# A change to a kernel

A Trainium2 kernel in Tile. Each change is traced through the code before it is run; then its result is given, and at the end why.

## The inputs

From the reference program:

~~~python
kernel_name = 'mk_adj_preln_d2_adj_1024_c7a37e'
def setup_inputs(seed: int = 0):
    np.random.seed(seed)
    _w = jnp.asarray
    def _rec_inputs():
        import jax
        import jax.numpy as jnp
        _gk = jax.random.key(seed)
        x = 7.22e-05 + 1 * jax.random.normal(jax.random.fold_in(_gk, 1), (2708, 1024), jnp.float32)
        _w = (1.0 + jnp.arange(2708, dtype=jnp.float32)) ** -0.5
        _w = _w / _w.mean()
        _pij = jnp.clip(0.0118168 * _w[:, None] * _w[None, :], 0.0, 1.0)
        _a = jax.random.uniform(jax.random.fold_in(_gk, 2), (2708, 2708)) < _pij
        adj = _a.astype(jnp.int32)
        return x, adj
    x, adj = _rec_inputs()
    def _L0_gnn_setup():
        import jax, jax.numpy as jnp
        import numpy as np
        N, D, O = (8192, 1024, 1024)
        key = jax.random.key(seed)
        ks = jax.random.split(key, 6)
        s = 1.0 / np.sqrt(D)
        x = jax.random.normal(ks[0], (N, D), dtype=jnp.float32)
        adj = jax.random.randint(ks[1], (N, N), 0, 2, dtype=jnp.int32)
        Wf = jax.random.normal(ks[2], (D, D), dtype=jnp.float32) * s
        Wg = jax.random.normal(ks[3], (D, D), dtype=jnp.float32) * s
        W = jax.random.normal(ks[4], (D, O), dtype=jnp.float32) * s
        bf = jnp.zeros((D,), dtype=jnp.float32)
        bg = jnp.zeros((D,), dtype=jnp.float32)
        bW = jnp.zeros((O,), dtype=jnp.float32)
        return {'x': x, 'adj': adj, 'Wf': Wf, 'bf': bf, 'Wg': Wg, 'bg': bg, 'W': W, 'bW': bW}
    _L0_gnn_all = _L0_gnn_setup()
    _L0_gnn_in = {k: v for k, v in _L0_gnn_all.items() if k in ('Wf', 'bf', 'Wg', 'bg', 'W', 'bW', )}
    del _L0_gnn_all
    def _L1_gnn_setup():
        import jax, jax.numpy as jnp
        import numpy as np
        N = 8192
        F_IN = 1024
        F_OUT = 1024
        ALPHA = 0.2
        NEG_INF = -9000000000000000.0
        key = jax.random.key(seed)
        k0, k1, k2, k3, k4 = jax.random.split(key, 5)
        input = jax.random.normal(k0, (N, F_IN), dtype=jnp.float32)
        W = jax.random.normal(k1, (F_IN, F_OUT), dtype=jnp.float32) * np.sqrt(2.0 / (F_IN + F_OUT)).astype(np.float32)
        a1 = jax.random.normal(k2, (F_OUT, 1), dtype=jnp.float32) * 0.05
        a2 = jax.random.normal(k3, (F_OUT, 1), dtype=jnp.float32) * 0.05
        adj = jax.random.randint(k4, (N, N), 0, 2, dtype=jnp.int32)
        return {'input': input, 'adj': adj, 'W': W, 'a1': a1, 'a2': a2}
    _L1_gnn_all = _L1_gnn_setup()
    _L1_gnn_in = {k: v for k, v in _L1_gnn_all.items() if k in ('W', 'a1', 'a2', )}
    del _L1_gnn_all
    return {
        "x": x,
        "adj": adj,
        "L0_gnn_Wf": _L0_gnn_in["Wf"],
        "L0_gnn_bf": _L0_gnn_in["bf"],
        "L0_gnn_Wg": _L0_gnn_in["Wg"],
        "L0_gnn_bg": _L0_gnn_in["bg"],
        "L0_gnn_W": _L0_gnn_in["W"],
        "L0_gnn_bW": _L0_gnn_in["bW"],
        "L1_gnn_W": _L1_gnn_in["W"],
        "L1_gnn_a1": _L1_gnn_in["a1"],
        "L1_gnn_a2": _L1_gnn_in["a2"],
    }
~~~

## The kernel

This version passes the check below. Parts that the changes do not touch are left out, as marked.

~~~python
from contextlib import ExitStack
import concourse.bass as bass
import concourse.tile as tile
from concourse import mybir
from concourse.masks import make_identity
from concourse._compat import with_exitstack
FP = mybir.dt.float32
BF = mybir.dt.bfloat16
I32 = mybir.dt.int32
AF = mybir.ActivationFunctionType
OP = mybir.AluOpType
AX = mybir.AxisListType
# ... lines 13 to 15 left out
P = 128
W = 512
B32 = 32
M1, M5, M6, M7, M3, M2, M4 = range(7)
BY_SCORES = (M1, M6, M5, M2, M7, M3, M4)
# ... lines 21 to 31 left out
        self.tc, self.nc, self.hold = tc, tc.nc, ()
# ... lines 33 to 51 left out
):
    nc = InOrder(tc)
    N, D = x.shape
    NC = D // P
    NH = NC // 2
    NP = N // W
    NM = P // 2
    NY = N - NP * W - P
    assert NP == 5 and 0 < NY <= B32 and NY % 2 == 0
    width = [W + NM, W + NM, W + NY, W, W]
    base = [sum(width[:p]) for p in range(NP)]
    F = W // P
    MONO, TINY = F * NP, F * NP + 1
    NT = TINY + 1
# ... lines 66 to 69 left out
    places.append([(slice(0, NM), base[0] + W), (slice(NM, P), base[1] + W)])
    places.append([(slice(B32 * g, B32 * g + NY), base[2] + W) for g in range(P // B32)])
    pieces = [[(t, P) for t in full(p)] + ([(MONO, NM), (MONO, NM), (TINY, NY)][p:p + 1] if p < 3 else [])
              for p in range(NP)]
    first_col = [sum(len(q) for q in pieces[:p]) for p in range(NP)]
    NCOL = sum(len(q) for q in pieces)
    HALF = first_col[1] + F
    col_of = {t: first_col[p] + i for p in reversed(range(NP)) for i, (t, _) in enumerate(pieces[p])}
    pairs = [(t, t + 1) for t in range(0, MONO, 2)]
    NQ = len(pairs)
    pair_of = {t: (t // 2, t % 2) for t in range(MONO)}
    LEFT = NQ
    units = pairs + [(MONO, TINY)]
# ... lines 83 to 91 stand in the diff
    dram = ctx.enter_context(tc.tile_pool(name="dram", bufs=1, space=bass.MemoryType.DRAM))
    def slot(name, shape=(P, WX), dt=FP):
        return slots.tile(list(shape), dt, tag="slot", name=name)
    def stream(name, shape=(P, D), dt=FP):
        return strm.tile(list(shape), dt, tag="strm", name=name)
    def in_16(o, i):
        n = o.shape[0]
        k = n // 16 * 16
        return [(o, i)] if n in (k, 1) or not k or i.shape[0] != n else [(o[:k], i[:k]), (o[k:], i[k:])]
    def load(o, i):
        for a, b in in_16(o, i):
            tc.keep_in_program_order(nc.sync.dma_start(a, b))
    def store(o, i):
        for a, b in in_16(o, i):
            nc.gpsimd.dma_start(a, b)
    def bank(name, shape=(P, W), dt=FP):
        return psum.tile(list(shape), dt, tag="bank", name=name)
    def both(name):
        return [gts.tile([P, NH * WX], FP, tag=f"gt{e}", name=f"{name}{e}") for e in range(2)]
    hs_d = [dram.tile([P, 8, NH, P], FP, name=f"hs_d{q}") for q in range(NQ)]
    NK = NQ // 2
    WH = W // 2
    hr_d = [dram.tile([P, 7, 2, 2, NK, WH], FP, name=f"hr{l}_d") for l in range(2)]
    hs2_d = [dram.tile([P, 7, 4, NK, WH], FP, name=f"hs2{l}_d") for l in range(2)]
    def rows_at(l, m, q):
        return hr_d[l][:, m, :, q % 2, q // 2]
    def as_blocks(t):
        return t.rearrange("p m (h c) -> p m h c", h=2) if len(t.shape) == 3 else t.rearrange("p (h c) -> p h c", h=2)
    hsl_d = dram.tile([P, 2, NH, P], FP, name="hsl_d")
    hgl_d = [dram.tile([P, 2, W + P], FP, name=f"hgl{l}_d") for l in range(2)]
    md_d = dram.tile([P, 7, NH, W], FP, name="md_d")
    wt_d = [dram.tile([P, 4, NH, W], FP, name=f"wt{l}_d") for l in range(2)]
    mk_d = [dram.tile([P, NQ + 1, 2, width[p]], BF, name=f"mk_d{p}") for p in range(NP)]
    r_d = [dram.tile([1, WX], FP, name=f"r_d{p}") for p in range(NP)]
    x1_d = [dram.tile([P if t < TINY else NY, D], FP, name=f"x1_d{t}") for t in range(NT)]
    ident = consts.tile([P, P], FP, name="ident")
    make_identity(nc, ident)
    eps = consts.tile([P, 1], FP, name="eps")
    nc.vector.memset(eps, EPS)
    ones = consts.tile([P, P], FP, name="ones")
    nc.vector.memset(ones, 1.0)
    tinyT = consts.tile([P, 2, NH, B32], FP, name="tinyT")
    carry = consts.tile([P, 2, NH, P], FP, name="carry")
    flip = [0]
    def copy(o, i):
        flip[0] ^= 1
        (nc.vector.tensor_copy if flip[0] else nc.scalar.copy)(o, i)
    later, credit = [], [0.0]
    ahead = [5]
    def put(us, go, fetch=None, takes_psum=False, ready=None):
        later.append([us, fetch, go, takes_psum, ready])
    def one():
        for it in later[:ahead[0]]:
            if it[1]:
                it[1]()
                it[1] = None
        us, _, go = later.pop(0)[:3]
        go()
        return us
    def behind(us, psum_free=False):
        credit[0] = min(credit[0] + us, 2 * us)
        while later and credit[0] > 0 and (psum_free or not later[0][3]) and (not later[0][4] or later[0][4]()):
            credit[0] -= one()
    def flush():
        while later:
            one()
    wab = [consts.tile([P, D], FP, name=f"wab{k}") for k in range(2)]
    def row_to_all(v, t):
        load(t, bass.AP(tensor=v.tensor, offset=v.offset, ap=[[0, P], [1, D]]))
        return t
    junk = consts.tile([P, W], BF, name="junk")
    def dot(o, a, b, more=0.0):
# ... lines 164 to 172 left out
    def spread(o, cols):
        at = 0
# ... lines 175 to 183 left out
    def columns_to_row(row, p, col):
        k = len(pieces[p])
        nc.gpsimd.dma_start(row[0:1, :W].rearrange("o (i p) -> p (o i)", p=P), col[:, :F])
        if k > F:
            n = pieces[p][F][1]
            nc.gpsimd.dma_start(row[0:1, W:W + n].rearrange("o n -> n o"), col[:n, F:k])
    def row_on_all(o, row, p, by=load):
        by(o[:, :width[p]], row[0:1, :width[p]].to_broadcast([P, width[p]]))
    def add(o, a, b):
        nc.vector.tensor_tensor(o, a, b, OP.add)
    def sub(o, a, b):
        nc.vector.tensor_tensor(o, a, b, OP.subtract)
# ... lines 196 to 216 left out
    def normalize(t, into=None):
        n = t[0].shape[0]
        if id(t) not in of_rows:
            moments(t)
        mv, rs = of_rows.pop(id(t))
        nc.vector.reciprocal(rs[:n, :1], rs[:n, :1])
        nc.vector.tensor_scalar(rs[:n, 1:], mv[:n, :1], rs[:n, :1], -1.0, op0=OP.mult, op1=OP.mult)
        for e in range(2):
            nc.scalar.activation((into or t)[e], t[e], AF.Relu, bias=rs[:n, 1:], scale=rs[:n, :1])
    def left_h(l, hm, ht):
        for e in range(2):
            store(hgl_d[l][:, e, :W], hm[e])
            for d in range(NH):
                g = slice(B32 * d, B32 * (d + 1))
                store(hgl_d[l][g, e, W:], ht[e][g, d * P:(d + 1) * P])
    def pair_h(l, q, ha, hb):
        n = P
        on = nc.vector
        if q >= NQ - F // 2:
            s1, s2, s3, s4 = (slot(f"g{i}")[:, :W] for i in range(4))
            for m, h in ((M1, ha[0]), (M2, hb[0]), (M4, hb[1])):
                store(rows_at(l, m, q), as_blocks(h))
            on.tensor_tensor(s1, ha[1], hb[1], OP.add)
            on.tensor_tensor(s2, s1, ha[0], OP.subtract)
            for m, h in ((M5, s1), (M6, s2)):
                store(rows_at(l, m, q), as_blocks(h))
            def rest():
                on.tensor_tensor(s4, hb[0], s2, OP.subtract)
                on.tensor_tensor(s3, ha[0], ha[1], OP.subtract)
                for m, h in ((M3, s4), (M7, s3)):
                    store(rows_at(l, m, q), as_blocks(h))
# ... lines 248 to 262 left out
    def sums_h():
# ... lines 264 to 271 left out
        def second(q, two):
            (a0, a1), (b0, b1) = ((t[:, 0], t[:, 1]) for t in two)
            sub(a0, b1, a0)
            sub(b0, b0, a0)
            store(rows_at(0, slice(M6, M7 + 1), q), as_blocks(two[0]))
            store(rows_at(0, M3, q), as_blocks(b0))
            store(rows_at(0, M5, q), as_blocks(b1))
            summed[0] += 1
        for q in range(NQ):
            two = []
            put(1.4, lambda q=q, two=two: first(q, two), lambda q=q, two=two: fetch(q, two))
            put(1.4, lambda q=q, two=two: second(q, two))
    BY_QUARTERS = (M2, M6, M7, M3, M4)
    made_quarters = {}
    def put_quarters(l, m, k):
        two = []
        def fetch():
            two.append(stream("hq", (P, 4, WH)))
            load(two[0], hr_d[l][:, m, :, :, k].rearrange("p h f c -> p (h f) c"))
        def go():
            a11, a12, a21, a22 = (two[0][:, i] for i in range(4))
            o = stream("hq2", (P, 4, WH))
            s1, s2, s3, s4 = (o[:, i] for i in range(4))
            add(s1, a21, a22)
            sub(s2, s1, a11)
            sub(s3, a11, a21)
            sub(s4, a12, s2)
            store(hs2_d[l][:, m, :, k], o)
            made_quarters[l, m] = made_quarters.get((l, m), 0) + 1
        put(1.7, go, fetch)
    def quarters_until(l, m):
        while made_quarters.get((l, m), 0) < NK:
            one()
# ... lines 305 to 307 left out
    r_ = consts.tile([P, NCOL], FP, name="r")
# ... lines 309 to 311 left out
        xs, hT = {}, {}
# ... lines 313 to 432 left out
        ps = bank("M_ps")
# ... lines 434 to 451 left out
    first_h = both("hT")
# ... lines 453 to 460 left out
    nc.hold = ("vector", "scalar")
# ... lines 462 to 486 left out
    while not turned_tiles.issuperset(t for t, _ in pieces[0]):
        one()
    picks = []
    for name, gs in (("pick_lo", (0, 1)), ("pick_hi", (0, 2, 3))):
        t = consts.tile([P, P], FP, name=name)
        cols = lambda g: ident[:, B32 * g:B32 * (g + 1)]
# ... lines 493 to 499 left out
    def accumulate(left, right, K, h, order, then, evict, name, prepare={}, rate=0.0, by_k=False, more={}, room=()):
        acc = {}
        at = {M1: "x", M2: "x", M5: "y", M3: "y", M6: "z", M7: "z", M4: "v" if by_k else "z"}
        for m in order:
            start = at[m] not in acc
            if start:
                acc[at[m]] = [bank(f"{name}{at[m]}{d}") for d in range(NH)]
            ps = [t[:, :h] for t in acc[at[m]]]
            whole = K - TAIL
            for k, d in ([(k, d) for k in range(whole) for d in range(NH)] + [(k, d) for d in range(NH) for k in range(whole, K)]
                         if by_k else [(k, d) for d in range(NH) for k in range(K)]):
                nc.tensor.matmul(ps[d], left(m, k, d), right(m, k), start=(start and k == 0), stop=(k == K - 1),
                                 skip_group_check=True)
                if by_k and d == NH - 1 and k < whole and (k % 3 == 2 or k == whole - 1):
                    behind(rate)
                if by_k and d == NH - 1 and k == K // 2 and (m, k) in more:
                    more[m, k]()
                if by_k and d == NH - 1 and k == whole - 1 and m in more:
                    more[m](ps)
                if k == K - 1:
                    evict[m](d, ps[d])
                    if not by_k:
                        behind(rate, m in room)
            if by_k:
                behind(rate)
            if m in prepare:
                prepare[m]()
            if m in then:
                then[m]()
    def in_pairs(name):
        return [slot(f"{name}_{g}", (P, 2, HX)) for g in range(2)]
# ... lines 531 to 561 stand in the diff
        L = {}
        def left(m, k, d):
            if m not in L:
                L.clear()
                if p == 0:
                    L[m] = [m_left.pop((m, k)) for k in range(NH)]
                else:
                    two = [stream(f"md{m}", (P, 2, W)) for _ in range(2)]
                    for g in range(2):
                        load(two[g], md_d[:, m, 2 * g:2 * g + 2, :])
# ... lines 572 to 579 stand in the diff
            for g in range(2):
                i = lambda t: t[g][:, :, :h]
                if m == M3:
                    sub(i(B[M5]), i(u2), i(B[M1]))
                elif m == M7:
                    sub(i(B[M6]), i(B[M3]), i(B[M5]))
                    sub(i(B[M7]), i(B[M3]), i(u2))
                else:
                    sub(i(B[M4]), i(B[M2]), i(B[M6]))
        ub = lambda d: u[:, d:d + 1]
        evict = {M1: lambda d, ps: nc.scalar.copy(part(m1, d), ps),
                 M5: lambda d, ps: add(part(m15, d), ps, part(m1, d)),
                 M2: lambda d, ps: nc.scalar.activation(part(B[M1], d), ps, AF.Identity, bias=ub(d)),
# ... lines 593 to 596 left out
        accumulate(left, right, NH, h, (M1, M2, M5, M6, M3, M7, M4), then, evict, "q",
                   {M1: second, M2: fourth, M3: lambda: sides(M3), M7: lambda: sides(M7), M4: lambda: sides(M4)},
                   rate=1.2 if p == 0 else 1.5, room=(M1, M2, M7, M4) if p == 0 else ())
# ... lines 600 to 648 left out
    def first_masks(p, step):
        fetch, convert, turn = makers[p]
        if step == 0:
            fetch(0)
            fetch(1)
        elif step == 1:
            convert(0)
        else:
            turn(0, 0)
            turn(0, 1)
# ... lines 659 to 667 left out
        for i, (_, n) in enumerate(pieces[p]):
# ... lines 669 to 675 left out
        for i, (_, n) in enumerate(pieces[p]):
            nc.vector.tensor_reduce(m[:n, i:i + 1], turned[i], AX.X, OP.max)
        return m
    def inverse_sums(p, acc):
        w = width[p]
        r = slot("rr")
        for o in range(0, w, w // 2):
            ps = bank("sum_ps")[:, :w // 2]
            nc.tensor.matmul(ps, ones, acc[:, o:o + w // 2], start=True, stop=True)
            nc.vector.reciprocal(r[:, o:o + w // 2], ps)
        return r
    exps, LAG = [0], 2
    def sums_until(n):
        while summed[0] < n:
            one()
    def exps_until(n):
        while exps[0] < n:
            one()
# ... lines 694 to 699 left out
    def aggregate(l, p, S, sm, then={}, rate=3.0):
# ... lines 701 to 703 left out
        lo, hi = slice(0, h), slice(h, w)
        T1 = [slot("T1", (P, 2, HX)) for _ in range((NQ + 1) // 2)]
        t1 = lambda q: T1[q // 2][:, q % 2, :h]
        wa_ = lambda q: S[pairs[q][0]]
        wb_ = lambda q: S[pairs[q][1]]
# ... lines 709 to 711 left out
        def second():
            exps_until(2 * NQ + 2 + LAG)
            for q in range(NQ):
                sub(wa_(q)[:, hi], wb_(q)[:, hi], wa_(q)[:, hi])
            for q in range(NQ):
                sub(wa_(q)[:, lo], wb_(q)[:, hi], t1(q))
        def fourth():
            for q in range(NQ):
                sub(wb_(q)[:, lo], wb_(q)[:, lo], wa_(q)[:, lo])
        hc = {}
        def left(m, q, d):
            k, f_ = q // 2, q % 2
            if (m, k) not in hc:
                hc[m, k] = stream("hc", (P, 4, WH))
                load(hc[m, k], hr_d[l][:, m, :, :, k].rearrange("p h f c -> p (h f) c"))
            return hc[m, k][:, d // 2 * 2 + f_, d % 2 * P:(d % 2 + 1) * P]
        def left_over(ps, e, s, start=False):
            two = stream("hl", (P, W + P))
            load(two, hgl_d[l][:, e])
            for d in range(NH):
                nc.tensor.matmul(ps[d], two[:, d * P:(d + 1) * P], S[MONO][:, s], start=start, stop=False,
                                 skip_group_check=True)
            for d in range(NH):
                g = slice(B32 * d, B32 * d + NY)
                nc.tensor.matmul(ps[d], two[g, W:], S[TINY][g, s], start=False, stop=start, skip_group_check=True)
        def into_m15():
            ps = [bank(f"gw{d}")[:, :h] for d in range(NH)]
            left_over(ps, 1, hi, True)
            for d in range(NH):
                add(get("m15", d), ps[d], get("m15", d))
        def right(m, q):
            if m == M5:
                return t1(q)
            s = wa_(q) if m in (M1, M6, M7) else wb_(q)
            return s[:, hi if m in (M3, M7) else lo]
        G = [None, None]
        tmp = {}
        part = lambda t, d: t[d // 2][:, d % 2, :h]
        def g(e, d, s):
            if G[0] is None:
                G[:] = both("gT")
            return G[e].rearrange("p (c i) -> p c i", c=NH)[:, d, s]
        def get(name, d):
            if name not in tmp:
                tmp[name] = in_pairs(name)
            return part(tmp[name], d)
# ... lines 758 to 764 left out
        order, prepare = (M1, M5, M2, M6, M3, M7, M4), {M5: second, M2: fourth}
        if first:
            order, prepare = (M1, M2, M4, M5, M6, M3, M7), {M1: second, M2: fourth}
            evict[M4] = lambda d, ps: add(get("m14", d), ps, get("m1", d))
            evict[M7] = lambda d, ps: (add(g(1, d, hi), ps, get("m15", d)), add(g(1, d, lo), ps, get("m14", d)))
        inverse = []
        of = lambda e, s: G[e].rearrange("p (c i) -> p c i", c=NH)[:, :, s]
        by = lambda s, k: inverse[0][:, s].rearrange("p (o i) -> p o i", o=1).to_broadcast([P, NH, k])
        def scale():
            for e, s, k in ((0, slice(0, w), w), (1, hi, h)):
                nc.gpsimd.tensor_tensor(of(e, s), of(e, s), by(s, k), OP.mult)
        accumulate(left, right, NQ, h, order, then, evict, "g",
                   {**prepare, M3: lambda: inverse.append(inverse_sums(p, sm)), M7: scale}, rate=rate,
                   by_k=True, more={M2: lambda ps: left_over(ps, 0, lo), M3: lambda ps: left_over(ps, 0, hi),
# ... lines 779 to 784 stand in the diff
        t1 = slot("wT1")[:, :W]
        sub(t1, b12, b11)
        sub(b12, b22, b12)
        sub(b22, b22, t1)
        sub(b21, b21, b22)
        for i, s in enumerate((t1, b22, b12, b21)):
            store(wt_d[l][:, i, k, :], s)
    def load_W(l, m):
        ts = [stream("w", (P, 2, W)) for _ in range(2)]
        for g, t in enumerate(ts):
            if m in (M1, M2, M3):
                r, c = (2 * g * P, 0) if m == M1 else ((2 * g + NH) * P, 0 if m == M2 else W)
# ... lines 797 to 800 left out
    def project(l, p, G, finish, then={}, by_pair=False, rate=2.0):
# ... lines 802 to 823 left out
        def for_other(m, w_):
# ... lines 825 to 828 left out
            for k in range(NH):
                if other == MONO:
                    nc.tensor.matmul(ps, carry[:, e, k], w_[k], start=(start and k == 0), stop=(k == NH - 1),
                                     skip_group_check=True)
# ... lines 833 to 845 left out
        for j, group in enumerate([[t] for t in todo] if by_pair else [todo]):
            acc, tmp = {}, {}
            left = lefts.pop(j)
            for m in order:
# ... lines 850 to 853 left out
                for i, (ta, tb, _, _) in enumerate(group):
# ... lines 855 to 857 left out
                    for k in range(NH):
                        nc.tensor.matmul(ps, left[i][m][:, k, :], w_[k], start=(start and k == 0), stop=(k == NH - 1),
                                         skip_group_check=True)
# ... lines 861 to 881 left out
                    behind(rate)
                if other and m in (M1, M2, M5, M3):
                    for_other(m, w_)
                if m in then:
                    then.pop(m)()
                if by_pair and m == M6 and j + 1 < len(todo):
                    lefts[j + 1] = [left_of(*todo[j + 1])]
    wa = consts.tile([P, 2, NC], FP, name="wa")
    f = [consts.tile([P, n], FP, name=f"f{k}") for k, n in enumerate((NCOL, NT))]
    f2s = consts.tile([P, NT], FP, name="f2s")
    for k in range(2):
# ... lines 893 to 898 stand in the diff
                    row_to_all(a, wab[k2])
                ab.extend(halves(t) for t in wab)
            rows[l, k] = [load_rows(w_in[l], c, "w_rows") for c in (k, k + NH)]
        def go(l, k):
            two = rows.pop((l, k))
            if l == 1:
                for i, c in enumerate((k, k + NH)):
# ... lines 906 to 914 stand in the diff
    known = set()
    mx = [None] * NP
    def once(q, k):
        return NY if units[q][k] == TINY else P
    def raise_max(p, q, k, mk):
        w, n = width[p], once(q, k)
        if mx[p] is None:
            mx[p] = slot(f"mx{p}")
            nc.gpsimd.memset(mx[p], -2 * BIG)
        t = units[q][k]
        nc.vector.scalar_tensor_tensor(mx[p][:n, :w], mk[:n], f[1][:n, t:t + 1], mx[p][:n, :w], op0=OP.add, op1=OP.max)
# ... lines 926 to 930 left out
    def scores(p, B):
        w = width[p]
        h = w // 2
        lo, hi = slice(0, h), slice(h, w)
# ... lines 935 to 941 left out
        S = [None] * NT
        rates = (0.6, 1.0, 0.65, 0.65, 0.65)
        lefts = {}
        def product(q, m, ps, start):
            n, i = P, BY_SCORES.index(m)
            if i % 2 == 0:
                t = stream("As", (P, 2, NH, P))
                lefts[q] = t
                k = min(2, 7 - i)
                load(t[:, :k].rearrange("p m c j -> p (m c j)"),
                     hs_d[q][:, i:i + k].rearrange("p m c j -> p (m c j)"))
            for c in range(NH):
                nc.tensor.matmul(ps[:n, :h], lefts[q][:, i % 2, c, :n], B[m][c // 2][:, c % 2, :h],
                                 start=(start and c == 0), stop=(c == NH - 1), skip_group_check=True)
# ... lines 956 to 971 left out
        nc.hold = ("vector",)
        left_over = None
# ... lines 974 to 1011 left out
        sm, st = slot("Sa"), slot("Sb")
        S[MONO], S[TINY] = sm, st
        X, Y, Z = (bank(f"s{k}") for k in "xyz")
# ... lines 1015 to 1036 left out
        for s, pick in zip((lo, hi), picks):
            V = bank("sv")
# ... lines 1039 to 1043 left out
        nc.hold = ()
        return S, acc
    def softmax(p, S, m):
        w = width[p]
        mb, sm = slot("mb"), slot("sm")
# ... lines 1049 to 1063 left out
        return sm
    def shifts1(p, between=None):
        k, t0 = len(pieces[p]), first_col[p]
        top = column_max(p, mx[p], between)[:, :k]
        f1 = f[0][:, t0:t0 + k]
        z, m, c, d = (stats.tile([P, 5], FP, name=nm)[:, :k] for nm in ("z", "m1", "none", "m2"))
        nc.vector.tensor_add(z, f1, top)
        nc.vector.tensor_scalar(c, top, -BIG / 2, None, op0=OP.is_ge)
        nc.vector.tensor_scalar(d, top, -BIG / 2, -BIG, op0=OP.is_lt, op1=OP.mult)
        nc.vector.scalar_tensor_tensor(m, z, ALPHA, z, op0=OP.mult, op1=OP.max)
        nc.vector.tensor_mul(m, m, c)
        nc.vector.tensor_add(m, m, d)
# ... lines 1076 to 1082 stand in the diff
            c = t if k else col_of[t]
            dot(f[k][:, c:c + 1], done_rows[t], halves(wab[k]))
            if k == 1:
                nc.vector.tensor_scalar(f2s[:, t:t + 1], f[1][:, t:t + 1], ALPHA, None, op0=OP.mult)
            elif t == MONO:
                nc.gpsimd.dma_start(f[0][:NM, HALF:HALF + 1], f[0][NM:, c:c + 1])
        q, k = pair_of.get(t, (LEFT, t - MONO))
        mine = units[q]
        whole = all(s in done_rows for s in mine)
        if panel_of[t] == NP - 1:
            done_rows[t] = row_halves("h_last")
            normalize(xt, done_rows[t])
# ... lines 1095 to 1101 left out
            else:
                raise_later.pop()()
                dots(1)
                raise_it()
                put(1.6, lambda: dots(0))
                rest = []
                make = lambda: rest.append(pair_h(1, q, *(done_rows[s] for s in pairs[q])))
                if q == NQ - 1:
                    got["zm"] = shifts1(0, make)
                else:
                    make()
# ... lines 1113 to 1118 stand in the diff
            for p in range(NP):
                if generated[p] > q:
                    put_max(p, q)
        put(1.5, lambda: moments(xt))
        put(0.5, lambda: normalize(xt))
        put(1.6, lambda: dots(0))
        put(1.6, lambda: dots(1))
        if whole and q == LEFT:
            put(0.0, lambda: left_h(1, *(done_rows[s] for s in mine)))
            put(0.0, met)
# ... lines 1129 to 1134 stand in the diff
        return [t[:, e] for e in range(2)]
    def bias_of_W(o, n, k):
        return bass.AP(tensor=bw.tensor, offset=bw.offset + o, ap=[[0, n], [1, k]])
    def finish0(p):
        xs, seen = {}, {}
        def start(ts):
            for t in ts:
                if p == NP - 1:
                    first_mask[t] = load_mask(0, *pair_of[t])
                if t == TINY:
# ... lines 1145 to 1177 left out
    got = {}
    generated = [0] * NP
    before, spreaded = {}, []
    def scores_before():
        w = width[0]
        f1b = slot("f1b")
        def go(q, mk):
            n, t = P, pairs[q][0]
            before[t] = slot("P")
            s = before[t][:n, :w]
            nc.scalar.activation(s, f1b[:n, :w], AF.Identity, bias=f2s[:n, t:t + 1], scale=ALPHA)
            nc.vector.scalar_tensor_tensor(s, f1b[:n, :w], f[1][:n, t:t + 1], s, op0=OP.add, op1=OP.max)
            add(s, s, mk[0][:n, :w])
        spread(f1b, columns_of(0, f[0][:, first_col[0]:]))
        for q in range(NQ):
            if panel_of[pairs[q][0]] < NP - 1 and panel_of[pairs[q][1]] < NP - 1:
                mk = []
                put(1.8, lambda q=q, mk=mk: go(q, mk), lambda q=q, mk=mk: mk.append(load_mask(0, q, 0)))
    def take_max(p):
        got["m"] = column_max(p, got["acc"])
    def take_softmax(p):
        got["sm"] = softmax(p, got["S"], got["m"])
    B = project_q(0, {M1: lambda: first_masks(0, 0), M2: lambda: first_masks(0, 1), M7: lambda: first_masks(0, 2)})
    G = {}
    for p in range(NP):
        got["S"], got["acc"] = scores(p, B)
        generated[p] = NQ + 1
# ... lines 1205 to 1237 stand in the diff
        w = width[p]
        ub, vb1, sm = slot("ub"), slot("vb1"), slot("sm")
        def spreads():
            spread(ub, columns_of(p, z))
            spread(vb1, columns_of(p, m))
        if p == 0:
            mb = slot("mb")
            spread(mb, columns_of(p, shift))
        else:
            spreads()
        S = [None] * NT
# ... lines 1249 to 1280 left out
    def finish1(p):
# ... lines 1282 to 1293 left out
        def go(t, e, c):
# ... lines 1295 to 1297 left out
            if t == TINY:
                for ps, to in by_quarters(out, places[t][0][1], e):
                    store(to, xs[t][e][ps])
                return
            for ps, r in places[t]:
                store(out[r:r + ps.stop - ps.start, e * W:(e + 1) * W], xs[t][e][ps])
        return start, None, go
    def take_shifts(p):
        flush()
        got["zm"] = shifts1(p)
    def take_weights(p):
        got["P"] = weights1(p, *got["zm"])
    take_weights(0)
    for p in range(NP):
# ... lines 1312 to 1319 stand in the diff
_OUTS = [((2708, 1024), "float32")]
def kernel(**inputs):
    import numpy as _np
    import concourse.bacc as _bacc
    import concourse.tile as _tile
    from concourse import mybir as _mybir
    from concourse.bass_utils import run_bass_kernel_spmd as _run
    nc = _bacc.Bacc("TRN2", target_bir_lowering=False, num_devices=1)
    arrays, args = {}, []
    for name in _INS:
        a = _np.ascontiguousarray(inputs[name])
        arrays[f"in_{name}_dram"] = a
        args.append(nc.dram_tensor(f"in_{name}_dram", a.shape, _mybir.dt.from_np(a.dtype), kind="ExternalInput").ap())
    for i, (shape, dtype) in enumerate(_OUTS):
        dt = _mybir.dt.from_np(_np.dtype(dtype))
        args.append(nc.dram_tensor(f"out_{i}_dram", shape, dt, kind="ExternalOutput").ap())
# ... lines 1336 to 1338 left out
    got = tuple(r.results[0][f"out_{i}_dram"] for i in range(len(_OUTS)))
    return got[0]
~~~

## The check

Each version is built for the chip and then run in the instruction-level simulator with its race detector on. The run must end, and the outputs must be finite and agree with the reference within bounds. A version can fail by a data race, a semaphore race, a deadlock, NaN or inf, wrong values, a read of memory that it has not written, or a refusal by the build. The simulator fills memory that was never written with NaN and refuses most reads of bytes that still belong to an earlier tile. Tile gives a tile its slot at its first write; tiles of one tag take their slots in the order in which the code first writes them, while other ready work may be reordered; a deadlock over slots is found when the kernel is built.

## Change 1, to the kernel above

~~~diff
--- before.py
+++ after.py
@@ -83,9 +83,8 @@
     order_of_units = [(q, k) for k in range(2) for q in range(NQ)] + [(LEFT, 0), (LEFT, 1)]
     WX, HX = width[0], width[0] // 2
     consts = ctx.enter_context(tc.tile_pool(name="consts", bufs=1))
-    slots = ctx.enter_context(tc.tile_pool(name="slots", bufs=48))
+    slots = ctx.enter_context(tc.tile_pool(name="slots", bufs=53))
     strm = ctx.enter_context(tc.tile_pool(name="strm", bufs=10))
-    quarters = ctx.enter_context(tc.tile_pool(name="quarters", bufs=5))
     gts = ctx.enter_context(tc.tile_pool(name="gts", bufs=1))
     stats = ctx.enter_context(tc.tile_pool(name="stats", bufs=4))
     psum = ctx.enter_context(tc.tile_pool(name="psum", bufs=8, space=bass.MemoryType.PSUM))
@@ -531,31 +530,36 @@
     def project_q(p, then={}):
         w = width[p]
         h = w // 2
-        R = first_h if p == 0 else both("hT")
-        lo, hi = (t.rearrange("p (c i) -> p c i", c=NH) for t in R)
+        halved = lambda t: [t.rearrange("p (c i) -> p c i", c=NH)[:, 2 * g:2 * g + 2] for g in range(2)]
+        lo, hi = ((halved(t) for t in first_h) if p == 0 else
+                  ([stream("hT", (P, 2, WX)) for _ in range(2)] for _ in range(2)))
         o = 0
         for t, n in pieces[p]:
             if p == 0:
                 break
             for e, side in enumerate((lo, hi)):
-                s = side[:, :, o:o + n]
-                if t == TINY:
-                    nc.scalar.copy(s, tinyT[:, e, :, :NY])
-                elif t == MONO:
-                    load(s, hsl_d[:, e, :, NM:])
-                else:
-                    q, k = pair_of[t]
-                    load(s, hs_d[q][:, (BY_SCORES.index(M4 if k else M2) if e else 7 if k else BY_SCORES.index(M1))])
+                for g in range(2):
+                    s, cs = side[g][:, :, o:o + n], slice(2 * g, 2 * g + 2)
+                    if t == TINY:
+                        nc.scalar.copy(s, tinyT[:, e, cs, :NY])
+                    elif t == MONO:
+                        load(s, hsl_d[:, e, cs, NM:])
+                    else:
+                        q, k = pair_of[t]
+                        load(s, hs_d[q][:, (BY_SCORES.index(M4 if k else M2) if e else 7 if k else BY_SCORES.index(M1)), cs])
             o += n
         T1 = in_pairs("qT1")
+        lo_, hi_ = slice(0, h), slice(h, w)
         for g in range(2):
-            sub(T1[g][:, :, :h], lo[:, 2 * g:2 * g + 2, h:w], lo[:, 2 * g:2 * g + 2, :h])
-        sub(lo[:, :, h:w], hi[:, :, h:w], lo[:, :, h:w])
+            sub(T1[g][:, :, :h], lo[g][:, :, h:w], lo[g][:, :, :h])
+        for g in range(2):
+            sub(lo[g][:, :, h:w], hi[g][:, :, h:w], lo[g][:, :, h:w])
         def second():
             for g in range(2):
-                sub(lo[:, 2 * g:2 * g + 2, :h], hi[:, 2 * g:2 * g + 2, h:w], T1[g][:, :, :h])
+                sub(lo[g][:, :, :h], hi[g][:, :, h:w], T1[g][:, :, :h])
         def fourth():
-            sub(hi[:, :, :h], hi[:, :, :h], lo[:, :, :h])
+            for g in range(2):
+                sub(hi[g][:, :, :h], hi[g][:, :, :h], lo[g][:, :, :h])
         B = [in_pairs(f"B{m}") for m in range(7)]
         m1, m15, u2 = in_pairs("m1"), in_pairs("m15"), in_pairs("u2")
         part = lambda t, d: t[d // 2][:, d % 2, :h]
@@ -572,8 +576,8 @@
                     L[m] = [two[k // 2][:, k % 2] for k in range(NH)]
             return L[m][k][:, d * P:(d + 1) * P]
         def right(m, k):
-            return {M1: lo[:, k, :h], M2: hi[:, k, :h], M3: hi[:, k, h:w], M5: T1[k // 2][:, k % 2, :h],
-                    M6: lo[:, k, :h], M7: lo[:, k, h:w], M4: hi[:, k, :h]}[m]
+            t, s = {M1: (lo, lo_), M2: (hi, lo_), M3: (hi, hi_), M5: (T1, lo_), M6: (lo, lo_), M7: (lo, hi_), M4: (hi, lo_)}[m]
+            return t[k // 2][:, k % 2, s]
         def plus(o, a, bias, b):
             nc.vector.scalar_tensor_tensor(o, a, bias, b, op0=OP.add, op1=OP.add)
         def sides(m):
@@ -779,6 +783,161 @@
                                     M4: lambda ps: left_over(ps, 1, lo), (M7, NQ // 2): into_m15})
         nc.vector.tensor_tensor(of(1, lo), of(1, lo), by(lo, h), OP.mult)
         return [t.rearrange("p (c i) -> p c i", c=NH) for t in G]
+    def aggregate_quartered(l, p, S, sm, then={}, rate=3.0, fine=1.2):
+        w = width[p]
+        h = w // 2
+        hb = h // 2
+        lo, hi = slice(0, h), slice(h, w)
+        T1 = [slot("T1", (P, 2, HX)) for _ in range(NK)]
+        t1 = lambda q: T1[q // 2][:, q % 2, :h]
+        wa_ = lambda q: S[pairs[q][0]]
+        wb_ = lambda q: S[pairs[q][1]]
+        G = both("gT")
+        quad = lambda e, s: G[e].rearrange("p (c i) -> p c i", c=NH)[:, :, s]
+        exps_until(NQ)
+        for q in range(NQ):
+            sub(t1(q), wa_(q)[:, hi], wa_(q)[:, lo])
+        def operand(m, q):
+            if m in (M5, M4):
+                return t1(q)
+            s = wa_(q) if m in (M1, M6, M7) else wb_(q)
+            return s[:, hi if m in (M3, M7) else lo]
+        hc = {}
+        def left(m, q, d):
+            k, f_ = q // 2, q % 2
+            if (m, k) not in hc:
+                hc[m, k] = stream("hc", (P, 4, WH))
+                load(hc[m, k], hr_d[l][:, m, :, :, k].rearrange("p h f c -> p (h f) c"))
+            return hc[m, k][:, d // 2 * 2 + f_, d % 2 * P:(d % 2 + 1) * P]
+        def part_of(m, k, i):
+            f_, b = i
+            return operand(m, 2 * k + f_)[:, b * hb:(b + 1) * hb]
+        sums = {}
+        def quarter_sums(m):
+            for k in range(NK):
+                r11, r12, r21, r22 = (part_of(m, k, i) for i in ((0, 0), (0, 1), (1, 0), (1, 1)))
+                four = slot("quarter", (P, 4, WX // 4))
+                t = {n: four[:, i, :hb] for i, n in enumerate((M5, M6, M7, M4))}
+                sub(t[M5], r12, r11)
+                sub(t[M6], r22, t[M5])
+                sub(t[M7], r22, r12)
+                sub(t[M4], r21, t[M6])
+                sums[m, k] = t
+        def inner_right(m, n, k):
+            return sums[m, k][n] if n in sums[m, k] else part_of(m, k, {M1: (0, 0), M2: (1, 0), M3: (1, 1)}[n])
+        def product(m, n, ps, start):
+            quarters_until(l, m)
+            t = stream("hc2", (P, NK, WH))
+            if n in (M1, M2, M4):
+                load(t, hr_d[l][:, m, int(n == M4), int(n != M1)])
+            else:
+                load(t, hs2_d[l][:, m, {M5: 0, M6: 1, M7: 2, M3: 3}[n]])
+            for k in range(NK):
+                for d in range(2):
+                    nc.tensor.matmul(ps[:, d], t[:, k, d * P:(d + 1) * P], inner_right(m, n, k),
+                                     start=(start and k == 0 and d == 0), stop=(k == NK - 1), skip_group_check=True)
+            behind(fine)
+        def bank2(name):
+            return bank(name)[:, :2 * hb].rearrange("p (d i) -> p d i", d=2)
+        def left_over(banks, e, s, fresh):
+            two = stream("hl", (P, W + P))
+            load(two, hgl_d[l][:, e])
+            cols = lambda b: slice(s.start + b * hb, s.start + (b + 1) * hb)
+            for (a, b), ps in banks.items():
+                for d in range(2):
+                    c = 2 * a + d
+                    nc.tensor.matmul(ps[:, d], two[:, c * P:(c + 1) * P], S[MONO][:, cols(b)],
+                                     start=((a, b) in fresh and d == 0), stop=False, skip_group_check=True)
+            for r in range(2):
+                for (a, b), ps in banks.items():
+                    d = r ^ b
+                    c = 2 * a + d
+                    g = slice(B32 * c, B32 * c + NY)
+                    nc.tensor.matmul(ps[:, d], two[g, W:], S[TINY][g, cols(b)], start=False, stop=True, skip_group_check=True)
+        def first_sums():
+            exps_until(2 * NQ + 2 + LAG)
+            quarter_sums(M2)
+        def second():
+            for q in range(NQ):
+                sub(wa_(q)[:, lo], wb_(q)[:, hi], t1(q))
+            for q in range(NQ):
+                sub(wa_(q)[:, hi], wb_(q)[:, hi], wa_(q)[:, hi])
+        def fourth():
+            for q in range(NQ):
+                sub(t1(q), wb_(q)[:, lo], wa_(q)[:, lo])
+        def first_product(d, ps):
+            nc.scalar.copy(quad(0, lo)[:, d], ps)
+            nc.scalar.copy(quad(1, lo)[:, d], ps)
+        accumulate(left, operand, NQ, h, (M1, M5), then,
+                   {M1: first_product, M5: lambda d, ps: add(quad(0, hi)[:, d], ps, quad(0, lo)[:, d])}, "g",
+                   {M5: second}, rate=rate, by_k=True, more={(M5, NQ // 2): first_sums})
+        inverse = []
+        by = lambda s, c, k: inverse[0][:, s].rearrange("p (o i) -> p o i", o=1).to_broadcast([P, c, k])
+        def scale():
+            for t, s, k in ((quad(0, slice(0, w)), slice(0, w), w), (quad(1, hi), hi, h)):
+                nc.gpsimd.tensor_tensor(t, t, by(s, NH, k), OP.mult)
+        place = {M2: [(0, lo)], M6: [(0, hi), (1, lo)], M7: [(1, hi), (1, lo)], M3: [(0, hi)], M4: [(1, lo)]}
+        more_of = {M2: (0, lo), M3: (0, hi), M4: (1, lo)}
+        def into_place(m, V, r):
+            for e, s in place[m]:
+                o = quad(e, s)[:, 2 * r:2 * r + 2]
+                add(o, V[r][:, :, :h], o)
+        def corner():
+            four = {(a, b): bank2("gu") for a in range(2) for b in range(2)}
+            left_over(four, 1, hi, four)
+            for (a, b), ps in four.items():
+                at = lambda e: quad(e, slice(h + b * hb, h + (b + 1) * hb))[:, 2 * a:2 * a + 2]
+                add(at(1), ps, at(0))
+        before_next = {M2: lambda: (fourth(), quarter_sums(M6)), M6: lambda: quarter_sums(M7),
+                       M7: lambda: quarter_sums(M3), M3: lambda: quarter_sums(M4)}
+        left_out = None
+        for m in BY_QUARTERS:
+            V = in_pairs("V")
+            c11, c12 = (V[0][:, :, b * hb:(b + 1) * hb] for b in range(2))
+            c21, c22 = (V[1][:, :, b * hb:(b + 1) * hb] for b in range(2))
+            X = bank2("gx")
+            product(m, M1, X, True)
+            nc.scalar.copy(c21, X)
+            if left_out:
+                left_out()
+            Z = bank2("gz")
+            product(m, M6, Z, True)
+            add(c12, Z, c21)
+            Y = bank2("gy")
+            product(m, M5, Y, True)
+            add(c22, Y, c21)
+            if m == M7:
+                corner()
+            if m in before_next:
+                before_next[m]()
+            product(m, M2, X, False)
+            if m not in more_of:
+                nc.scalar.copy(c11, X)
+            product(m, M7, Z, False)
+            add(c22, Z, c22)
+            product(m, M3, Y, False)
+            if m in more_of:
+                U = bank2("gu")
+                left_over({(0, 0): X, (0, 1): Y, (1, 0): Z, (1, 1): U}, *more_of[m], [(1, 1)])
+                nc.scalar.copy(c11, X)
+            add(c12, Y, c12)
+            if m in more_of:
+                add(c22, U, c22)
+            into_place(m, V, 0)
+            def left_out(m=m, V=V, Z=Z, c21=c21):
+                product(m, M4, Z, False)
+                add(c21, Z, c21)
+                into_place(m, V, 1)
+                if m == M3:
+                    scale()
+            if m == M6:
+                inverse.append(inverse_sums(p, sm))
+            if m in then:
+                then[m]()
+        left_out()
+        o = quad(1, lo)
+        nc.vector.tensor_tensor(o, o, by(lo, NH, h), OP.mult)
+        return [t.rearrange("p (c i) -> p c i", c=NH) for t in G]
     w_in = [w0, w1]
     def right_of_W(l, k, los, his):
         b11, b12, b21, b22 = los[:, :W], los[:, W:], his[:, :W], his[:, W:]
@@ -893,6 +1052,7 @@
         nc.vector.memset(f[k], 0.0)
     def prepare_W():
         ab, rows = [], {}
+        todo_W[0] = 2 * NH
         def fetch(l, k):
             if l == 1 and not ab:
                 for k2, a in enumerate((a1, a2)):
@@ -906,9 +1066,14 @@
                     for j in range(2):
                         dot(wa[:, j, c:c + 1], halves(two[i]), ab[j])
             right_of_W(l, k, *two)
+            todo_W[0] -= 1
         for l in range(2):
             for k in range(NH):
                 put(2.7 if l == 0 else 8.0, lambda l=l, k=k: go(l, k), lambda l=l, k=k: fetch(l, k))
+    todo_W = [0]
+    def flush_W():
+        while todo_W[0]:
+            one()
     def spread_wa():
         for k in range(2):
             spread(wab[k], [wa[:, k, c:c + 1] for c in range(NC)])
@@ -1076,7 +1241,7 @@
         sub(z, f1, m)
         nc.vector.scalar_tensor_tensor(c, f1, ALPHA, m, op0=OP.mult, op1=OP.subtract)
         return z, c, m
-    done_rows, first_mask, raise_later = {}, {}, []
+    done_rows, first_mask, raise_later, quads_met = {}, {}, [], {}
     def rows_done(t, xt):
         done_rows[t] = xt
         def dots(k):
@@ -1113,6 +1278,9 @@
                 rest[0]()
                 for p in range(1, NP):
                     put_max(p, q)
+                if q == NQ - 1:
+                    for m in BY_QUARTERS:
+                        put_quarters(1, m, q // 2)
             return
         def met():
             known.add(q)
@@ -1129,6 +1297,10 @@
         elif whole:
             put(2.7, lambda: pair_h(1, q, *(done_rows[s] for s in pairs[q])))
             put(0.0, met)
+            quads_met[q // 2] = quads_met.get(q // 2, 0) + 1
+            if quads_met[q // 2] == 2:
+                for m in BY_QUARTERS:
+                    put_quarters(1, m, q // 2)
     def halves_of_tiny(name):
         t = slot(name)[:, :2 * P].rearrange("p (e j) -> p e j", e=2)
         nc.gpsimd.memset(t, 0.0)
@@ -1205,33 +1377,31 @@
         ahead[0] = 2
         S = got["S"]
         hooks = {M1: lambda p=p: take_max(p), M2: lambda p=p: take_softmax(p)}
+        masks = {m: lambda i=i, p=p: first_masks(p + 1, i) for i, m in enumerate((M6, M3, M7) if p == 0 else (M1, M5, M7))}
         if p == 0:
+            for t in range(1, NP):
+                columns_to_row(r_d[t], t, r_[:, first_col[t]:])
             hooks[M1] = lambda: (take_max(0), sums_until(3))
             sums_h()
+            B = project_q(1, hooks)
+            ahead[0] = 1
+            G[0] = aggregate(0, 0, S, got["sm"], {M4: lambda: sums_until(NQ), M5: prepare_W, **masks})
+            ahead[0] = 2
+            for m in BY_QUARTERS:
+                for k in range(NK):
+                    put_quarters(0, m, k)
+            continue
+        if p == 1:
+            flush_W()
+            spread_wa()
+        nc.hold = ("vector",)
+        project(0, p - 1, G.pop(p - 1), finish0(p - 1), hooks)
+        nc.hold = ()
+        if p == NP - 1:
+            scores_before()
+        G[p] = aggregate_quartered(0, p, S, got["sm"])
         if p + 1 < NP:
-            B = project_q(p + 1, hooks)
-        else:
-            nc.hold = ("vector",)
-            project(0, p - 1, G.pop(p - 1), finish0(p - 1), hooks)
-            nc.hold = ()
-            scores_before()
-        then = {M4: lambda: sums_until(NQ), M5: prepare_W} if p == 0 else {}
-        ahead[0] = 1 if p == 0 else 2
-        if p == NP - 2:
-            then[M2] = lambda: first_masks(NP - 1, 0)
-            then[M6] = lambda: first_masks(NP - 1, 1)
-            then[M7] = lambda: first_masks(NP - 1, 2)
-        G[p] = aggregate(0, p, S, got["sm"], then)
-        if p == 0:
-            flush()
-            ahead[0] = 2
-            for s in range(1, NP):
-                columns_to_row(r_d[s], s, r_[:, first_col[s]:])
-            spread_wa()
-        if p < NP - 2:
-            project(0, p, G.pop(p), finish0(p), {M1: lambda p=p: first_masks(p + 1, 0),
-                                                 M5: lambda p=p: first_masks(p + 1, 1),
-                                                 M7: lambda p=p: first_masks(p + 1, 2)})
+            B = project_q(p + 1, masks)
     flush()
     project(0, NP - 1, G.pop(NP - 1), finish0(NP - 1), by_pair=True, rate=0.0)
     def weights1(p, z, m, shift):
@@ -1312,8 +1482,8 @@
         S, sm = got["P"]
         then = {}
         if p + 1 < NP:
-            then = {M3: lambda p=p: take_shifts(p + 1), M7: lambda p=p: take_weights(p + 1)}
-        g = aggregate(1, p, S, sm, then, rate=4.0)
+            then = dict(zip((M7, M3) if p else (M3, M7), (lambda p=p: take_shifts(p + 1), lambda p=p: take_weights(p + 1))))
+        g = (aggregate_quartered if p else aggregate)(1, p, S, sm, then, rate=4.0)
         project(1, p, g, finish1(p), by_pair=(p == NP - 1), rate=1.7)
 _INS = ["x", "adj", "L0_gnn_Wf", "L0_gnn_bf", "L0_gnn_Wg", "L0_gnn_bg", "L0_gnn_W", "L0_gnn_bW",
         "L1_gnn_W", "L1_gnn_a1", "L1_gnn_a2"]
~~~

### Trace

**Step 1. Hunks in order.**
- Pools: `slots` 48→53, `quarters` deleted.
- `project_q`: for p>0, `hT` becomes four `strm` tiles `(P, 2, WX)` instead of `gts`; loads and subs are split by g; `right` is reindexed.
- New `aggregate_quartered`: tags `slot`, `strm`, `bank`, `gt0/gt1`; DRAM `hr_d`, `hs2_d`, `hgl_d`.
- `todo_W`, `flush_W`: a counter and a partial drain.
- `quads_met`, `put_quarters(1, …)` in `rows_done`.
- Main loop: `project(0, p-1)` runs after `scores(p)`, `columns_to_row` is earlier, `project_q(p+1)` follows aggregation for p>0.
- Layer 1: the quartered form for p≥1, with `then` order M7, M3.

**Step 2. Sizes.** N=2708, so NP=5 and NY=20; widths are 576, 576, 532, 512, 512. F=4, MONO=20, NT=22, NQ=10, NK=5, NH=4, WH=256. Hence h=288, 288, 266, 256, 256 and hb=144, 144, 133, 128, 128. A `bank2` view has at most 288 fp32 columns, inside one 512-column bank. `quarter` is 4·144=576 floats, exactly a slot.

**Step 3. Does SBUF still fit?** `hc2` is 5·256·4=5120 B, the largest printed stream (`hT` is 4608).
- slots 53·2304=122112
- strm 10·5120=51200
- gts 2·9216=18432
- sum 191744
- consts: ident 512, ones 512, tinyT 1024, carry 4096, wab 8192, junk 1024, picks 1024, total 16384; r, wa, f, f2s, eps add about 430

That gives about 208560 B. The Trainium skill's SBUF page leaves about 208 KiB, 212992 B. About 4.4 KB remains for `stats` (printed tiles are 20 bytes, four buffers) and unprinted tiles. No overflow is shown, though the total is not complete. `quarters` appears in no printed use; unprinted uses cannot be judged.

**Step 4. Accumulation flags.** `start=(start and k == 0 and d == 0)`: X at k=0, d=0 clears the bits of the whole bank on all quadrants, as the PSUM page states. Then d=1, k=0 has no flag and finds clear bits, so it overwrites; k=1..4 add. The later M2 into X has `start=False` and adds. Would d=1 be wiped? Only a second `first_mm` could do so, and none is issued. U is fresh: its MONO d=0 starts and d=1 overwrites. This holds also for `corner`, where all four banks are fresh.

**Step 5. Row tiles into one bank.** TINY products use rows 32c. For r=0, c=0→X, 1→Y, 2→Z, 3→U. For r=1, `d = r ^ b` gives c=1→X, 0→Y, 3→Z, 2→U. X gets row tile 0 and later row tile 1, the pairing the skill warns about. The second X write reuses row tile 1 after its own Y write, which was issued after X's first; the TensorE page says matmuls start and complete in program order. With equal widths, X's first write completes no later than the Y write. Overlap between the two X writes is thereby excluded. Operands start at 0/32/64/96, a legal position.

**Step 6. Inner algebra.** `put_quarters` stores s1=a21+a22, s2=s1−a11, s3=a11−a21, s4=a12−s2; the product map {M5:0, M6:1, M7:2, M3:3} agrees. `hr_d[..., int(n == M4), int(n != M1)]` gives a11, a12, a22. Right sums: b12−b11, b22−that, b22−b12, b21−second.
- c11=P1+P2
- c12=(P6+P1)+(P5+P3)
- c22=P1+P5+(P6+P7)
- c21=P1+(P6+P7+P4)

All four are the correct blocks. Left-over blocks go (0,0)→X, (0,1)→Y, (1,0)→Z, (1,1)→U, for X, Y and Z after the intermediate eviction, and each before the final one.

**Step 7. Outer algebra.** P1 goes into quad(0,lo) and (1,lo); (0,hi)=P5+P1. M2 adds to (0,lo). M6 adds to (0,hi) and (1,lo). In M7, `left_out()` of M6 runs before `corner()`, so (1,hi)=left-over+P1+P5+P6, then +P7. M3 adds to (0,hi), M4 to (1,lo). Operands: `second` overwrites wa lo after M1, and wa hi after t1; `fourth` overwrites t1 after M5, during M2. M4 then reads t1. Scaling runs in M3's `left_out`, after (0,hi) and (1,hi) are final; (1,lo) is scaled last. `inverse` exists from M6.

**Step 8. Are quarters written before reading?** `quarters_until(l, m)` runs `one()` until five are made. Layer 0: 25 jobs are put after `aggregate(0, 0)`, whose M4 hook reaches `sums_until(NQ)`. Layer 1: units 0..7 reach `quads_met == 2` per panel after `pair_h` is queued; unit 9 puts k=4 after `rest[0]()`. Five per m exist, so the loop ends and never pops an empty list.

**Step 9. PSUM count.** In M7, X, Z, Y and four `gu` give 7 of 8; M6's Z was emptied by `left_out`. The M1/M5 phase uses 4+4, all evicted before X. `behind(fine)` does not run jobs marked `takes_psum`.

**Step 10. Slot count, worst case (0, 4).** Just after `quarter_sums(M6)`: S 22, T1 5, sums 5+5, V 2, sm 1, mx 5, `before` 8: 53, the bound. At M6's first copy: V[0] of M2 is gone, new V[1] comes: 53 again. `rr` enters when V[0] has gone, and sm leaves after `inverse_sums`. M7: 22+5+10+2+1+5+8=53. It fits with nothing to spare, if f1b and row temporaries are finished. Should f1b coincide with the eighth `before` at a peak, a 54th would wait. Credit of about 24 from M1/M5 precedes the peak; the queue's exact length depends on unprinted lines. Layer 1 at M3's `take_weights` has about 2+5+10+1+1 plus 25 new plus mx: under 53.

**Step 11. Streams.** `project_q(1)` holds hT 4, md 2, and two pending pairs of sum tiles, 4: 10 of 10. Loads stay in order, and each md pair is released by matmuls already written. Row-job tiles in later panels are not printed.

**Step 12. Loop order.** `flush_W()` runs before `spread_wa()` overwrites `wab`, and before `project(0, 0)` reads `wt_d`; `todo_W[0]=8` is set at M5 and drops once per `go`. `gt` tags: `project(0, p-1)` ends before the new `gT`; hT no longer competes. `columns_to_row` reads r_ after scores(0), which has consumed every tile's `hs_d`. `put_max` runs in `met` for each generated panel, so delayed projection still covers these (p, q). Mask steps 0, 1, 2 follow execution order: M6, M3, M7 in the first aggregate, M1, M5, M7 in `project_q`.

**Step 13. Weighing.** No certain fault was found. The riskiest new access is the TINY products into shared banks, closed by `d = r ^ b`. The remaining risks are a slot deadlock at 53, then an SBUF refusal. The forecast is a pass.

Verdict before the run: it passes the check (chance of passing: 70 in 100).

### Result

The version failed with a data race.

~~~text
PsumBankConflict: PSUM bank conflict (core 0): PE WRITE(gx_5483) and the earlier PE WRITE(gx_5483) both use PSUM bank 7, partitions 0-31, and nothing orders them: the earlier instruction is PE instruction #1852 and engine PE is only synchronized with PE instructions through #1833. PSUM collision: two Tensor Engine matmuls from different row tiles (stationary operands at SBUF partitions 0 and 32, tiling mode 32x128) write the same PSUM bank quadrant (partitions 0-127 and 0-127) without ordering. The PE array runs different row tiles of one tiling mode concurrently; on trn2 this is NRT error 1004 (PSUM_COLLISION) at 4 or more fp32 columns per matmul and silently wrong sums at 1-2 columns.
Prior Instruction I-5631 :  PE Matmult out=[dt.float32@gx_5483_set:[[512, 128], [1, 144]]] in=[dt.float32@Sb_4876_set:[[576, 20], [1, 144]], dt.float32@hl_5621_set+512:[[640, 20], [1, 128]]] start_tensor_calc=False stop_tensor_calc=True tile_size=(32, 128) tile_position=(0, 0) 
Current Instruction I-5635 :  PE Matmult out=[dt.float32@gx_5483_set+144:[[512, 128], [1, 144]]] in=[dt.float32@Sb_4876_set+18432:[[576, 20], [1, 144]], dt.float32@hl_5621_set+20992:[[640, 20], [1, 128]]] start_tensor_calc=False stop_tensor_calc=True tile_size=(32, 128) tile_position=(32, 0)  update:S[PE_49]+=13
~~~

## Trying a fix

The message names two TINY products in `left_over` of `aggregate_quartered`: I-5631 writes half d=0 of `gx_5483` from row tile 0, and I-5635 writes half d=1, at +144, from row tile 32. The change put output blocks c=2a and 2a+1 into one bank while `g = slice(B32 * c, B32 * c + NY)` still picks the row tile by block, so every bank meets two. Step 5 saw this pair and trusted issue order and `d = r ^ b`, but row tiles run concurrently and no wait stands between. The repair tried here gives each bank one row tile. `places` maps TINY's four groups to the same rows, so group 2a+b can serve bank (a, b), once `hl` holds both blocks there. Rearranging the load leaves `hgl_d` and `aggregate` alone and mends `corner` too.

~~~diff
--- before.py
+++ after.py
@@ -841,6 +841,10 @@
             return bank(name)[:, :2 * hb].rearrange("p (d i) -> p d i", d=2)
         def left_over(banks, e, s, fresh):
-            two = stream("hl", (P, W + P))
-            load(two, hgl_d[l][:, e])
+            two = stream("hl", (P, W + 2 * P))
+            load(two[:, :W], hgl_d[l][:, e, :W])
+            for a, b in banks:
+                for d in range(2):
+                    to, at = B32 * (2 * a + b), B32 * (2 * a + d)
+                    load(two[to:to + B32, W + d * P:W + (d + 1) * P], hgl_d[l][at:at + B32, e, W:])
             cols = lambda b: slice(s.start + b * hb, s.start + (b + 1) * hb)
             for (a, b), ps in banks.items():
@@ -849,10 +853,10 @@
                     nc.tensor.matmul(ps[:, d], two[:, c * P:(c + 1) * P], S[MONO][:, cols(b)],
                                      start=((a, b) in fresh and d == 0), stop=False, skip_group_check=True)
-            for r in range(2):
+            for d in range(2):
                 for (a, b), ps in banks.items():
-                    d = r ^ b
-                    c = 2 * a + d
-                    g = slice(B32 * c, B32 * c + NY)
-                    nc.tensor.matmul(ps[:, d], two[g, W:], S[TINY][g, cols(b)], start=False, stop=True, skip_group_check=True)
+                    r = B32 * (2 * a + b)
+                    g = slice(r, r + NY)
+                    nc.tensor.matmul(ps[:, d], two[g, W + d * P:W + (d + 1) * P], S[TINY][g, cols(b)],
+                                     start=False, stop=True, skip_group_check=True)
         def first_sums():
             exps_until(2 * NQ + 2 + LAG)
~~~

Bank (a, b) now takes both TINY halves from row tile 32(2a+b), and the four banks use four different row tiles, so the reported pair cannot recur, in `corner` either. `hl` grows to 3072 bytes, under the 5120 of `hc2`, and no tile or bank is added. Eight small loads per call are new, each over whole 32-row groups. The build had already got past slot allocation. A later fault that the first one hid, or a wrong value, is the main risk. Chance of passing: 72 in 100.

The patched version passed the check.

The pass confirms that the race is gone and that values agree with row group 2a+b serving both halves of its bank. This is a cure: no PSUM tile takes TINY products from two row tiles, so no wait is needed between them. The patched version was not run on a chip. It keeps the whole change and gives up only the single `hl` load, now nine.

## Why change 1 failed

The rule is on the PSUM page: different row tiles must not write one bank × quadrant at the same time, and software has to synchronise them. Within one tile, Tile adds nothing beyond queue order between two TensorE accesses to a bank with no other engine's access between them.

The older `aggregate` is safe because each `ps[d]` has its own bank and meets only row group d.

A chip may meet this fault: the PSUM page measured error 1004 for such pairs. Whether this spacing overlaps on one was not run.

The trace in hindsight. Step 5 found the right pair and the right hazard, then closed it with "Overlap between the two X writes is thereby excluded." It assumed that, on reaching row tile 1 again, the second X write must follow the completion of Y. The TensorE page gives program-order starts and completions, but it also says that one matmul's drain overlaps the next one's fill, and that row tiles start about 4 ns apart. A start in order is not a start after completion, so Y may still be draining when X is written again, and the order of starts cannot stand as proof that the first X write is done.

Step 13 then named `d = r ^ b` as the closing line, though that line only reorders.

The slot and SBUF doubts of steps 10 and 3 did not materialise: the failing version was built and ran up to the race, and the patched version passed with the same pools.

To carry over. When several short-K matmuls write one PSUM bank × quadrant, list the start partition of each one's stationary operand. If two row tiles of one tiling mode appear with no wait or explicit drain between them, issue order or matmuls placed between them are not synchronisation.
